# A change to a kernel

A Trainium2 kernel in Tile for eight cores. Each change is traced through the code before it is run; then its result is given, and at the end why.

## The inputs

From the reference program:

~~~python
kernel_name = 'mk_adaln_d1_jaxref_r2_58bae6'
_drawn_inputs = setup_float32
def setup_float32(seed: int=0):
    np.random.seed(seed)
    _w = jnp.asarray
    def _L0_attn_setup():
        import jax, jax.numpy as jnp
        import numpy as np
        B, T, D, H = (4, 512, 512, 16)
        key = jax.random.key(0)
        ks = jax.random.split(key, 7)
        x = jax.random.normal(ks[0], (B, T, D), dtype=jnp.float32)
        scale = 0.02
        Wq = jax.random.normal(ks[1], (D, D), dtype=jnp.float32) * scale
        Wk = jax.random.normal(ks[2], (D, D), dtype=jnp.float32) * scale
        Wv = jax.random.normal(ks[3], (D, D), dtype=jnp.float32) * scale
        bq = jax.random.normal(ks[4], (D,), dtype=jnp.float32) * scale
        bk = jax.random.normal(ks[5], (D,), dtype=jnp.float32) * scale
        bv = jax.random.normal(ks[6], (D,), dtype=jnp.float32) * scale
        temperature = jnp.ones((H, 1, 1), dtype=jnp.float32)
        return {'x': x, 'Wq': Wq, 'bq': bq, 'Wk': Wk, 'bk': bk, 'Wv': Wv, 'bv': bv, 'temperature': temperature}
    _L0_attn_in = _L0_attn_setup()
    def _L0_ffn_setup():
        import jax, jax.numpy as jnp
        import numpy as np
        CAPACITY_FACTOR = 0.5
        key = jax.random.key(0)
        ks = jax.random.split(key, 5)
        B, S, D, F = (4, 2048, 512, 2048)
        scale_in = 1.0 / np.sqrt(D)
        scale_ff = 1.0 / np.sqrt(F)
        return {'hidden_states': jax.random.normal(ks[0], (B, S, D), dtype=jnp.float32), 'w_router': jax.random.normal(ks[1], (D,), dtype=jnp.float32) * scale_in, 'W1': jax.random.normal(ks[2], (D, F), dtype=jnp.float32) * scale_in, 'b1': jnp.zeros((F,), dtype=jnp.float32), 'W2': jax.random.normal(ks[3], (F, D), dtype=jnp.float32) * scale_ff, 'b2': jnp.zeros((D,), dtype=jnp.float32)}
    _L0_ffn_in = _L0_ffn_setup()
    _L0_c = _w((lambda *s: np.random.randn(*s).astype(np.float32) * 0.05)(8, 512))
    _L0_wmod = _w((lambda *s: np.random.randn(*s).astype(np.float32) * 0.05)(512, 6 * 512) * 512 ** (-0.5))
    _d = {'L0_attn_x': _L0_attn_in['x'], 'L0_attn_Wq': _L0_attn_in['Wq'], 'L0_attn_bq': _L0_attn_in['bq'], 'L0_attn_Wk': _L0_attn_in['Wk'], 'L0_attn_bk': _L0_attn_in['bk'], 'L0_attn_Wv': _L0_attn_in['Wv'], 'L0_attn_bv': _L0_attn_in['bv'], 'L0_attn_temperature': _L0_attn_in['temperature'], 'L0_ffn_w_router': _L0_ffn_in['w_router'], 'L0_ffn_W1': _L0_ffn_in['W1'], 'L0_ffn_b1': _L0_ffn_in['b1'], 'L0_ffn_W2': _L0_ffn_in['W2'], 'L0_ffn_b2': _L0_ffn_in['b2'], 'L0_c': _L0_c, 'L0_wmod': _L0_wmod}
    _x0 = _d['L0_attn_x']
    _d['L0_attn_x'] = jax.random.normal(jax.random.fold_in(jax.random.key(0), 1), (8, 1024, 512), dtype=_x0.dtype)
    del _x0
    return _d
def setup_float32(seed=0):
    import zlib
    import numpy as np
    out = dict(_drawn_inputs(seed))
    spreads = {'L0_attn_temperature': (1.0, 0.6), 'L0_ffn_b1': (0.0, 0.8), 'L0_ffn_b2': (0.0, 0.711)}
    factors = {'L0_attn_Wq': 6.634,
     'L0_attn_bq': 8.0,
     'L0_attn_Wk': 7.442,
     'L0_attn_bk': 8.0,
     'L0_attn_Wv': 7.631,
     'L0_attn_bv': 8.0}
    for name, (base, spread) in spreads.items():
        noise = np.random.default_rng([zlib.crc32(name.encode()), seed]).standard_normal(out[name].shape)
        drawn = base * np.exp(spread * noise) if base else spread * noise
        out[name] = jnp.asarray(drawn.astype(out[name].dtype))
    for name, factor in factors.items():
        out[name] = (out[name] * factor).astype(out[name].dtype)
    return out
def setup_inputs():
    return {k: jnp.asarray(v).astype(jnp.bfloat16) for k, v in setup_float32(0).items()}
~~~

## The kernel

This version passes the check below.

~~~python
from concourse import mybir
import concourse.bass as bass
from concourse.mybir import AluOpType as Op, ActivationFunctionType as AF, AxisListType as AX, EngineType as ET
F32 = mybir.dt.float32
BF = mybir.dt.bfloat16
F16 = mybir.dt.float16
NB, H, DH, T, D, F = 8, 16, 32, 1024, 512, 2048
ALL8 = [list(range(8))]
def input_shard_spec():
    ax = ("core_a", "core_b", "hbm")
    return {
        "L0_attn_x": (None, ax, None),
        "L0_attn_temperature": (ax, None, None),
    }
def kernel(tc, ins, outs):
    with (
        tc.sbuf_pool(name="const", bufs=1) as cp,
        tc.sbuf_pool(name="b1", bufs=1) as b1,
        tc.sbuf_pool(name="b2", bufs=2) as b2,
        tc.sbuf_pool(name="b3", bufs=3) as b3,
        tc.sbuf_pool(name="b5", bufs=5) as b5,
        tc.sbuf_pool(name="ep", bufs=22) as ep,
        tc.sbuf_pool(name="st", bufs=8) as st,
        tc.psum_pool(name="ps", bufs=3) as ps,
        tc.psum_pool(name="pm", bufs=1) as pm,
        tc.tile_pool(name="dr", bufs=1, space=bass.MemoryType.DRAM) as dr,
        tc.tile_pool(name="dr2", bufs=2, space=bass.MemoryType.DRAM) as dr2,
    ):
        Body(tc, tc.nc, ins, outs[0], cp, b1, b2, b3, b5, ep, st, ps, pm, dr, dr2).run()
class Thread:
    def __init__(self, gen):
        self.gen, self.tag = gen, None
class Body:
    def __init__(self, tc, nc, ins, out, cp, b1, b2, b3, b5, ep, st, ps, pm, dr, dr2):
        self.__dict__.update(locals())
        self.X = ins["L0_attn_x"]
    def free(self, kind):
        self.lock[kind] = None
    def advance(self, t):
        tag = next(t.gen, "end")
        if tag == "end":
            self.threads.remove(t)
        t.tag = tag
    def step(self):
        for t in list(self.threads):
            if t.tag is None:
                self.advance(t)
        for kind in (("mf", "mp") if self.last == "mp" else ("mp", "mf")):
            for t in self.threads:
                if t.tag == kind and self.lock[kind] in (None, t):
                    self.lock[kind] = t
                    self.last = kind
                    self.advance(t)
                    return
    def spawn(self, gen):
        t = Thread(gen)
        self.threads.append(t)
    def bank(self, kind, dt=F32, shape=(128, 512)):
        return self.pm.tile(list(shape), dt, name=kind)
    def load_wmod(self, s):
        t = self.b3.tile([128, 4, D], BF, name="wm")
        self.nc.sync.dma_start(t[:], self.ins["L0_wmod"][:, s * D:(s + 1) * D].rearrange("(k p) n -> p k n", p=128))
        self.wmod[s] = t
    def setup(self):
        nc, cp, ins = self.nc, self.cp, self.ins
        sy = nc.sync
        cc = cp.tile([8, D], BF, name="cc")
        sy.dma_start(cc[:], ins["L0_c"][:, :])
        self.load_x(0)
        self.load_wmod(1)
        self.load_wmod(0)
        self.W = {}
        for n in ("Wk", "Wv", "Wq"):
            t = cp.tile([128, 4, D], BF, name=n)
            sy.dma_start(t[:], ins["L0_attn_" + n][:, :].rearrange("(k p) n -> p k n", p=128))
            self.W[n] = t
        tb = cp.tile([128, 2], BF, name="tb")
        nc.scalar.dma_start(tb[:], ins["L0_attn_temperature"][:, :, :].rearrange("h a b -> (h a b)").partition_broadcast(128))
        bk = cp.tile([128, D], BF, name="bk")
        nc.scalar.dma_start(bk[:], ins["L0_attn_bk"][:].partition_broadcast(128))
        idf = self.idf = cp.tile([128, 128], F32, name="idf")
        nc.gpsimd.memset(idf[:], 0.0)
        nc.gpsimd.affine_select(out=idf[:], in_=idf[:], compare_op=Op.not_equal, fill=1.0, base=0,
                                pattern=[[-1, 128]], channel_multiplier=1)
        self.idb = cp.tile([32, 32], BF, name="idb")
        nc.vector.tensor_copy(self.idb[:], idf[0:32, 0:32])
        self.idh = cp.tile([128, 128], F16, name="idh")
        nc.vector.tensor_copy(self.idh[:], idf[:])
        self.mhalf = cp.tile([128, 1], F32, name="mhalf")
        nc.gpsimd.memset(self.mhalf[:], -0.5)
        self.ones_b = cp.tile([128, 128], BF, name="ones_b")
        nc.gpsimd.memset(self.ones_b[:], 1.0)
        self.ones_f = cp.tile([128, 128], F32, name="ones_f")
        nc.gpsimd.memset(self.ones_f[:], 1.0)
        self.bm = cp.tile([128, 3, D], BF, name="bm")
        nc.gpsimd.memset(self.bm[:], 0.0)
        for i, n in enumerate(("L0_attn_bv", "L0_ffn_b2", "L0_attn_bq")):
            nc.scalar.dma_start(self.bm[0:1, i, :], ins[n][:].unsqueeze(0))
        self.tmp = cp.tile([128, 1], F32, name="tmp")
        for q in range(0, 128, 32):
            nc.gpsimd.tensor_copy(self.tmp[q:q + 32, :], tb[q:q + 32, (q // 32) % 2:(q // 32) % 2 + 1])
        self.bkt = cp.tile([128, D], F32, name="bkt")
        nc.gpsimd.tensor_scalar(self.bkt[:], bk[:], self.tmp[:], None, Op.mult)
        pt = self.bank("mf", BF, (128, 4, 8))
        for k in range(4):
            nc.tensor.transpose(pt[:, k, :], cc[:, k * 128:(k + 1) * 128], self.idb[0:8, 0:8])
        th = cp.tile([128, 4, 8], F32, name="th")
        nc.scalar.activation(th[:], pt[:], AF.Tanh, scale=0.5)
        c32 = cp.tile([128, 4, 8], F32, name="c32")
        nc.vector.tensor_scalar(c32[:], pt[:], 0.5, None, Op.mult)
        sil = cp.tile([128, 4, 8], F32, name="sil")
        nc.vector.scalar_tensor_tensor(sil[:], th[:], 1.0, c32[:], Op.add, Op.mult)
        cT = self.cT = cp.tile([128, 4, 2, 8], F16, name="cT")
        nc.vector.tensor_copy(cT[:, :, 0, :], sil[:])
        nc.vector.tensor_tensor(cT[:, :, 1, :], sil[:], cT[:, :, 0, :], Op.subtract)
        mv, rs = self.stats(self.xt[0][:])
        xn = self.b1.tile([128, D], F32, name="xn")
        nc.vector.tensor_scalar(xn[:], self.xt[0][:], mv[:, 0:1], rs[:], Op.subtract, Op.mult)
        P0 = self.ps.tile([128, 2, 512], F32, name="S")
        for s in (1, 0):
            for k in range(4):
                nc.tensor.matmul(P0[:, s, :], cT[:, k, 0, 0:1].broadcast_to([128, 128]), self.wmod[s][:, k, :],
                                 start=(k == 0), stop=(k == 3))
        xm = self.b1.tile([128, D], F32, name="xm")
        nc.vector.scalar_tensor_tensor(xm[:], P0[:, 1, :], 1.0, xn[:], Op.add, Op.mult)
        h0 = self.b2.tile([128, D], F16, name="h16")
        nc.vector.tensor_tensor(h0[:], xm[:], P0[:, 0, :], Op.add)
        return h0
    def setup2(self):
        nc, cp, ins = self.nc, self.cp, self.ins
        sy = nc.sync
        self.modd = self.dr.tile([8, 6 * D], F16, name="modd")
        self.load_wmod(2)
        brow = cp.tile([20, 128], BF, name="brow")
        todo = [1, 0, 2, 3, 4, 5]
        for i, s in enumerate(todo):
            yield "mf"
            p = self.bank("mf")
            parts = (0, 1) if s in (2, 5) else (0,)
            for k in range(4):
                for v in parts:
                    nc.tensor.matmul(p[0:8, :], self.cT[:, k, v, :], self.wmod[s][:, k, :],
                                     start=(k == 0 and v == 0), stop=(k == 3 and v == parts[-1]))
            if i + 3 < 6:
                self.load_wmod(todo[i + 3])
            yield None
            r = self.b2.tile([8, D], F16, name="modr")
            if s in (1, 4):
                nc.vector.tensor_scalar(r[:], p[0:8, :], 1.0, None, Op.add)
            elif s in (2, 5):
                ab = self.b1.tile([8, D], F32, name="mab")
                sg = self.b1.tile([8, D], F32, name="msg")
                nc.scalar.activation(ab[:], p[0:8, :], AF.Abs, scale=2.0)
                nc.vector.tensor_scalar(sg[:], p[0:8, :], 0.0, -0.5, Op.is_ge, Op.add)
                nc.vector.scalar_tensor_tensor(r[:], ab[:], 0.5, sg[:], Op.max, Op.mult)
            else:
                nc.scalar.activation(r[:], p[0:8, :], AF.Copy)
            self.free("mf")
            sy.dma_start(self.modd[:, s * D:(s + 1) * D], r[:])
            self.mod_ready += 1
            if i == 1:
                sy.dma_start(brow[0:16, :], ins["L0_ffn_b1"][:].rearrange("(f p) -> f p", p=128))
                sy.dma_start(brow[16:20, :], ins["L0_ffn_w_router"][:].rearrange("(f p) -> f p", p=128))
            if i == 4:
                self.W1 = cp.tile([128, 4, F], BF, name="W1")
                sy.dma_start(self.W1[:], ins["L0_ffn_W1"][:, :].rearrange("(k p) n -> p k n", p=128))
        yield "mf"
        p = self.bank("mf", BF, (128, 20))
        nc.tensor.transpose(p[:], brow[:], self.idb[0:20, 0:20])
        yield None
        self.bc = cp.tile([128, 20], BF, name="bc")
        nc.vector.tensor_copy(self.bc[:], p[:])
        self.free("mf")
        io = cp.tile([128, 8], F32, name="io")
        nc.gpsimd.iota(io[0:64, :], pattern=[[128, 8]], base=0, channel_multiplier=2, allow_small_or_imprecise_dtypes=True)
        nc.gpsimd.iota(io[64:128, :], pattern=[[128, 8]], base=1, channel_multiplier=2, allow_small_or_imprecise_dtypes=True)
        self.tie = cp.tile([128, 1], F32, name="tie")
        pid = nc.gpsimd.partition_id()
        nc.gpsimd.tensor_scalar(self.tie[:], io[:, bass.ds(pid, 1)], -1e-7, None, Op.mult)
        self.W2 = cp.tile([128, 16, D], BF, name="W2")
        sy.dma_start(self.W2[:], ins["L0_ffn_W2"][:, :].rearrange("(k p) n -> p k n", p=128))
        self.w_ready = True
    def load_x(self, b):
        t = self.b3.tile([128, D], BF, name="xt")
        for a in range(2):
            self.nc.sync.dma_start(t[a * 64:(a + 1) * 64, :],
                                   self.X[b, :, :].rearrange("(q a) c -> a q c", a=2)[a])
        self.xt[b] = t
    def load_mod(self, b, part):
        lo, hi = ((0, 2), (2, 5), (5, 6))[part]
        t = (self.b5 if part == 2 else self.b2).tile([128, hi - lo, D], F16, name=f"mod{part}")
        self.nc.sync.dma_start(t[:], self.modd[b, lo * D:hi * D].rearrange("(s c) -> s c", c=D).partition_broadcast(128))
        return t
    def stats(self, src):
        nc, st = self.nc, self.st
        s6 = st.tile([128, 6], F32, name="s6")
        mv = st.tile([128, 2], F32, name="mv")
        rs = st.tile([128, 1], F32, name="rs")
        nc.vector.bn_stats(s6[:], src)
        nc.vector.bn_aggr(mv[:], s6[:])
        nc.gpsimd.tensor_scalar(rs[:], mv[:, 1:2], 1e-5, None, Op.add)
        nc.gpsimd.tensor_tensor(rs[:], rs[:], self.mhalf[:], Op.pow)
        return mv, rs
    def norm(self, src, mv, rs, scale, shift, pool, name, fast=False):
        nc = self.nc
        eng = nc.vector if fast else nc.gpsimd
        xn = self.b1.tile([128, D], F32, name="xn")
        eng.tensor_scalar(xn[:], src, mv[:, 0:1], rs[:], Op.subtract, Op.mult)
        xm = self.b1.tile([128, D], F32, name="xm")
        eng.tensor_tensor(xm[:], xn[:], scale, Op.mult)
        h = pool.tile([128, D], F16, name=name)
        eng.tensor_tensor(h[:], xm[:], shift, Op.add)
        return h
    def transposes(self, h):
        p = self.bank("mp", F16, (128, 4, 128))
        for k in range(4):
            self.nc.tensor.transpose(p[:, k, :], h[:, k * 128:(k + 1) * 128], self.idh[:])
        return p
    def prologue(self, b, h=None):
        nc = self.nc
        if b + 1 < NB:
            self.load_x(b + 1)
        if h is None:
            while self.mod_ready < 2:
                yield None
            xt = self.xt[b]
            m = self.load_mod(b, 0)
            mv, rs = self.stats(xt[:])
            yield None
            h = self.norm(xt[:], mv, rs, m[:, 1, :], m[:, 0, :], self.b2, "h16")
            for _ in range(3):
                yield None
        yield "mp"
        p = self.transposes(h)
        yield None
        hT = self.b2.tile([128, 4, 128], F16, name="hT")
        nc.scalar.activation(hT[:], p[:], AF.Copy)
        self.free("mp")
        yield "mp"
        p = self.bank("mp")
        for k in range(4):
            nc.tensor.matmul(p[:], hT[:, k, :], self.W["Wk"][:, k, :], start=(k == 0), stop=(k == 3))
        yield None
        K = self.b2.tile([128, D], F16, name="K")
        nc.vector.scalar_tensor_tensor(K[:], p[:], self.tmp[:], self.bkt[:], Op.mult, Op.add)
        self.free("mp")
        K2 = self.b2.tile([128, D], F16, name="K2")
        nc.sync.dma_start(K2[64:128, :], K[0:64, :])
        nc.sync.dma_start(K2[0:64, :], K[64:128, :])
        yield "mp"
        p = self.bank("mp")
        for k in range(4):
            nc.tensor.matmul(p[:], hT[:, k, :], self.W["Wv"][:, k, :], start=(k == 0), stop=False)
        nc.tensor.matmul(p[:], self.ones_b[:], self.bm[:, 0, :], start=False, stop=True)
        yield None
        V = self.b2.tile([128, D], F16, name="V")
        nc.scalar.activation(V[:], p[:], AF.Copy)
        self.free("mp")
        self.blk[b] = dict(K=K, K2=K2, V=V)
        yield "mp"
        p = self.bank("mp", F32, (128, 4, 128))
        for j in range(4):
            for k in range(4):
                nc.tensor.matmul(p[:, j, :], self.W["Wq"][:, k, j * 128:(j + 1) * 128], hT[:, k, :],
                                 start=(k == 0), stop=False)
            nc.tensor.matmul(p[:, j, :], self.bm[:, 2, j * 128:(j + 1) * 128], self.ones_b[:],
                             start=False, stop=True)
        yield None
        qT = self.b2.tile([128, 4, 128], BF, name="qT")
        nc.scalar.activation(qT[:], p[:], AF.Copy)
        self.free("mp")
        self.blk[b]["qT"] = qT
    def s_mm(self, g):
        nc = self.nc
        b, i = divmod(g, 16)
        a, j, h = i // 8, (i // 2) % 4, i % 2
        B = self.blk[b]
        S = self.ps.tile([128, 2, 512], F32, name="S")
        for sh in range(2):
            src = B["K"] if sh == a else B["K2"]
            q = sh * 64 + h * 32
            nc.tensor.matmul(S[:, sh, :], src[q:q + 32, j * 128:(j + 1) * 128], B["V"][q:q + 32, :],
                             start=True, stop=True, tile_position=(q, 0))
        self.S[g] = S
    def s_max(self, g):
        m = self.st.tile([128, 1], F32, name="mx")
        self.nc.vector.tensor_reduce(m[:], self.S[g][:], AX.XY, Op.max, negate=True)
        self.mx[g] = m
    def s_exp(self, g):
        b, i = divmod(g, 16)
        if i == 0:
            self.Z[b] = self.b2.tile([128, 16], F32, name="Z")
            self.E[b] = []
        e = self.ep.tile([128, 2, 512], BF, name="e")
        self.nc.scalar.activation(e[:].rearrange("p a b -> p (a b)"), self.S[g][:].rearrange("p a b -> p (a b)"), AF.Exp,
                                  bias=self.mx[g][:], accum_out=self.Z[b][:, i:i + 1])
        self.E[b].append(e)
        del self.S[g], self.mx[g]
    def epilogue(self, b):
        nc = self.nc
        fast = b == NB - 1
        B, Z, E = self.blk[b], self.Z[b], self.E[b]
        rz = self.b2.tile([128, 16], F32, name="rz")
        nc.vector.reciprocal(rz[:], Z[:])
        qz = self.b2.tile([128, 2, 4, 2, 32], BF, name="qz")
        for a in range(2):
            for h in range(2):
                nc.gpsimd.tensor_tensor(
                    qz[:, a, :, h, :], B["qT"][:, :, a * 64 + h * 32:a * 64 + h * 32 + 32],
                    rz[:].rearrange("p (a j h) -> p a j h", a=2, j=4)[:, a, :, h].unsqueeze(2).broadcast_to([128, 4, 32]), Op.mult)
        while self.mod_ready < 6:
            yield None
        M = self.load_mod(b, 1)
        gb = self.load_mod(b, 2)[:, 0, :]
        yield None
        yield "mp"
        p = self.bank("mp")
        for a in range(2):
            for j in range(4):
                for h in range(2):
                    for sh in range(2):
                        q = sh * 64 + h * 32
                        nc.tensor.matmul(p[q:q + 32, :], qz[:, a, j, h, :], E[a * 8 + j * 2 + h][:, sh, :],
                                         start=(a == 0 and j == 0), stop=(a == 1 and j == 3), tile_position=(0, q))
            yield "mp" if a == 0 else None
        t = self.b1.tile([128, D], F32, name="agt")
        nc.vector.tensor_tensor(t[:], p[:], M[:, 0, :], Op.mult)
        self.free("mp")
        x2 = self.b5.tile([128, D], F32, name="x2")
        (nc.vector if fast else nc.gpsimd).tensor_tensor(x2[:], t[:], self.xt[b][:], Op.add)
        yield None
        if not fast:
            yield None
        mv, rs = self.stats(x2[:])
        yield None
        h = self.norm(x2[:], mv, rs, M[:, 2, :], M[:, 1, :], self.b5, "h2", fast)
        if not fast:
            for _ in range(3):
                yield None
        yield "mp"
        p = self.transposes(h)
        yield None
        h2T = self.b3.tile([128, 4, 128], F16, name="h2T")
        nc.scalar.activation(h2T[:], p[:], AF.Copy)
        self.free("mp")
        B.update(h2T=h2T, h2=h, x2=x2, gb=gb)
        yield "mp"
        p = self.bank("mp")
        for k in range(4):
            nc.tensor.matmul(p[:, 0:1], h2T[:, k, :], self.bc[:, 16 + k:17 + k], start=(k == 0), stop=(k == 3))
        yield None
        sc = self.st.tile([128, 1], F32, name="sc")
        nc.vector.tensor_tensor(sc[:], p[:, 0:1], self.tie[:], Op.add)
        nsc = self.st.tile([128, 1], F32, name="nsc")
        nc.gpsimd.tensor_scalar(nsc[:], sc[:], -1.0, None, Op.mult)
        dg = self.b1.tile([128, 128], F32, name="dg")
        nc.gpsimd.tensor_scalar(dg[:], self.idf[:], sc[:], None, Op.mult)
        yield None
        yield "mp"
        nc.tensor.matmul(p[:, 128:256], self.ones_f[:], dg[:], start=True, stop=True)
        yield None
        row = self.b1.tile([1, 128], F32, name="row")
        nc.scalar.activation(row[:], p[0:1, 128:256], AF.Copy)
        self.free("mp")
        sig = self.st.tile([128, 1], F32, name="sig")
        nc.scalar.activation(sig[:], sc[:], AF.Tanh, scale=0.5)
        rows = self.dr2.tile([1, 8, 128], F32, name="rows")
        with self.tc.collective(replica_groups=ALL8, shared_outs=[rows[:]], sems=1) as cc:
            inc = cc.remote_dma_broadcast_einops(rows[:], row[:], remote_sem=cc.sems[0], repeat="R p f -> S p R f")
            cc.wait_inc(cc.sems[0], inc, acquire=[rows[:]])
        rb = self.b1.tile([128, 8 * 128], F32, name="rb")
        nc.sync.dma_start(rb[:], rows[0, :, :].rearrange("r f -> (r f)").partition_broadcast(128))
        for _ in range(8):
            yield None
        sm = self.st.tile([128, 1], F32, name="sm")
        junk = self.b1.tile([128, 8 * 128], BF, name="junk")
        nc.scalar.activation(junk[:], rb[:], AF.Sign, bias=nsc[:], accum_out=sm[:])
        yield None
        ct = self.st.tile([128, 1], F32, name="ct")
        nc.vector.tensor_scalar(ct[:], sm[:], 0.0, 0.5, Op.is_lt, Op.mult)
        coef = self.st.tile([128, 1], F32, name="coef")
        nc.vector.scalar_tensor_tensor(coef[:], sig[:], 1.0, ct[:], Op.add, Op.mult)
        B["coef"] = coef
    def ff1(self, b, gelu):
        nc = self.nc
        while "h2T" not in self.blk[b]:
            yield None
        h2T = self.blk[b]["h2T"]
        g = self.b2.tile([128, 16, 128], F16, name="g")
        self.blk[b]["g"] = g
        for u in range(4):
            yield "mf"
            p = self.bank("mf", F32, (128, 4, 128))
            for f in range(4):
                for k in range(4):
                    nc.tensor.matmul(p[:, f, :], self.W1[:, k, (u * 4 + f) * 128:(u * 4 + f + 1) * 128], h2T[:, k, :],
                                     start=(k == 0), stop=(k == 3))
            yield None
            nc.vector.tensor_tensor(g[:, u * 4:u * 4 + 4, :], p[:],
                                    self.bc[:, u * 4:u * 4 + 4].unsqueeze(2).broadcast_to([128, 4, 128]), Op.add)
            self.free("mf")
            if gelu:
                nc.scalar.activation(g[:, u * 4:u * 4 + 4, :], g[:, u * 4:u * 4 + 4, :], AF.Gelu_apprx_tanh)
    def ff2(self, b):
        nc = self.nc
        B = self.blk[b]
        yield "mf"
        p = self.bank("mf")
        for u in range(4):
            for f in range(u * 4, u * 4 + 4):
                nc.tensor.matmul(p[:], B["g"][:, f, :], self.W2[:, f, :], start=(f == 0), stop=False)
            if u < 3:
                yield "mf"
        nc.tensor.matmul(p[:], self.ones_b[:], self.bm[:, 1, :], start=False, stop=True)
        yield None
        while "coef" not in B:
            yield None
        fast = b == NB - 1
        eng = nc.vector if fast else nc.gpsimd
        w = self.b1.tile([128, D], F32, name="w")
        nc.vector.scalar_tensor_tensor(w[:], p[:], B["coef"][:], B["h2"][:], Op.mult, Op.add)
        self.free("mf")
        w2 = self.b1.tile([128, D], F32, name="w2")
        eng.tensor_tensor(w2[:], w[:], B["gb"], Op.mult)
        fin = self.b2.tile([128, D], BF, name="fin")
        eng.tensor_tensor(fin[:], w2[:], B["x2"][:], Op.add)
        self.send(b, fin)
    def send(self, b, fin):
        ev = self.b1.tile([128, 8, D], BF, name="ev")
        with self.tc.collective(replica_groups=ALL8, shared_outs=[ev[:]], sems=1) as cc:
            inc = cc.remote_dma_broadcast_einops(ev[:], fin[:], remote_sem=cc.sems[0], repeat="R p f -> S p R f")
            cc.wait_inc(cc.sems[0], inc, acquire=[ev[:]])
        for a in range(2):
            self.nc.sync.dma_start(self.out[b, :, :].rearrange("(r q a) c -> a q r c", r=8, a=2)[a],
                                   ev[a * 64:(a + 1) * 64, :, :])
    def ffn(self):
        nc = self.nc
        while not self.w_ready:
            yield None
        for grp in ((0, 1), (2, 3), (4, 5), (6,), (7,)):
            tail = len(grp) == 1
            for b in grp:
                while b not in self.blk:
                    yield None
                yield from self.ff1(b, tail)
            if not tail:
                yield None
                for b in grp:
                    g = self.blk[b]["g"][:].rearrange("p f t -> p (f t)")
                    nc.scalar.activation(g, g, AF.Gelu_apprx_tanh)
            for b in grp:
                yield from self.ff2(b)
    def run(self):
        self.blk, self.S, self.mx, self.Z, self.E, self.xt, self.wmod = {}, {}, {}, {}, {}, {}, {}
        self.threads, self.lock, self.last = [], {"mp": None, "mf": None}, "mp"
        self.mod_ready, self.w_ready = 0, False
        with self.tc.manual_schedule(engines={ET.PE, ET.Activation, ET.DVE}):
            h0 = self.setup()
            t0 = Thread(self.prologue(0, h0))
            self.threads.append(t0)
            while 0 not in self.blk:
                self.step()
            self.spawn(self.setup2())
            self.spawn(self.ffn())
            self.main()
    def main(self):
        N = NB * 16
        self.s_mm(0)
        self.s_mm(1)
        self.s_max(0)
        for g in range(N):
            b, i = divmod(g, 16)
            if i == 0:
                if b > 0:
                    self.spawn(self.epilogue(b - 1))
                if b + 1 < NB:
                    self.spawn(self.prologue(b + 1))
            if g + 1 < N:
                self.s_max(g + 1)
            self.s_exp(g)
            if g + 2 < N:
                self.s_mm(g + 2)
            self.step()
        self.spawn(self.epilogue(NB - 1))
        while self.threads:
            self.step()
~~~

## The check

Each version is built for the chip and then run in the instruction-level simulator with its race detector on. The run must end, and the outputs must be finite and agree with the reference within bounds. A version can fail by a data race, a semaphore race, a deadlock, NaN or inf, wrong values, a read of memory that it has not written, or a refusal by the build. The simulator fills memory that was never written with NaN and refuses most reads of bytes that still belong to an earlier tile. Tile gives a tile its slot at its first write; tiles of one tag take their slots in the order in which the code first writes them, while other ready work may be reordered; a deadlock over slots is found when the kernel is built. The race detector takes semaphore waits and drains, with what follows from them, as order. Queue order serves between TensorE's matmuls and transposes, except in the row-tile case below; on another engine it does not order a compute instruction's write after an earlier compute instruction's read, whatever the distance. It also counts as data races, when nothing orders them, two engines on one PSUM bank and 32-partition quadrant, reads included; two matmuls from different row tiles of one tiling mode into one bank and quadrant; and two Pool instructions in which different Q7 cores both read or both write the same 16 partitions, the cores being counted from each operand's start partition. A wait on an engine's compute instruction covers its earlier compute instructions. Most reads of SBUF or PSUM bytes last written under another tensor's name are refused, padding included.

## Change 1, to the kernel above

~~~diff
--- before.py
+++ after.py
@@ -18,6 +18,7 @@
         tc.sbuf_pool(name="b1", bufs=1) as b1,
         tc.sbuf_pool(name="b2", bufs=2) as b2,
         tc.sbuf_pool(name="b3", bufs=3) as b3,
+        tc.sbuf_pool(name="b4", bufs=4) as b4,
         tc.sbuf_pool(name="b5", bufs=5) as b5,
         tc.sbuf_pool(name="ep", bufs=22) as ep,
         tc.sbuf_pool(name="st", bufs=8) as st,
@@ -26,12 +27,12 @@
         tc.tile_pool(name="dr", bufs=1, space=bass.MemoryType.DRAM) as dr,
         tc.tile_pool(name="dr2", bufs=2, space=bass.MemoryType.DRAM) as dr2,
     ):
-        Body(tc, tc.nc, ins, outs[0], cp, b1, b2, b3, b5, ep, st, ps, pm, dr, dr2).run()
+        Body(tc, tc.nc, ins, outs[0], cp, b1, b2, b3, b4, b5, ep, st, ps, pm, dr, dr2).run()
 class Thread:
     def __init__(self, gen):
-        self.gen, self.tag = gen, None
+        self.gen, self.tag, self.bank = gen, None, None
 class Body:
-    def __init__(self, tc, nc, ins, out, cp, b1, b2, b3, b5, ep, st, ps, pm, dr, dr2):
+    def __init__(self, tc, nc, ins, out, cp, b1, b2, b3, b4, b5, ep, st, ps, pm, dr, dr2):
         self.__dict__.update(locals())
         self.X = ins["L0_attn_x"]
     def free(self, kind):
@@ -41,20 +42,33 @@
         if tag == "end":
             self.threads.remove(t)
         t.tag = tag
-    def step(self):
+    def lights(self):
         for t in list(self.threads):
             if t.tag is None:
                 self.advance(t)
-        for kind in (("mf", "mp") if self.last == "mp" else ("mp", "mf")):
-            for t in self.threads:
-                if t.tag == kind and self.lock[kind] in (None, t):
-                    self.lock[kind] = t
-                    self.last = kind
-                    self.advance(t)
-                    return
-    def spawn(self, gen):
+    def pick(self, kind):
+        for t in sorted(self.threads, key=lambda t: t.pri):
+            tag = (t.tag or "").rstrip("-")
+            if tag in (kind, "any") and self.lock[kind] in (None, t):
+                self.lock[kind] = t
+                t.bank = kind
+                cost = 0.3 if t.tag.endswith("-") else 1.0
+                self.advance(t)
+                return cost
+        return 0
+    def units(self, budget=2.0):
+        while budget > 0:
+            c = self.pick("mp")
+            budget -= c
+            d = self.pick("mf") if budget > 0 else 0
+            budget -= d
+            if not c and not d:
+                return
+    def spawn(self, gen, pri=1):
         t = Thread(gen)
+        t.pri = pri
         self.threads.append(t)
+        return t
     def bank(self, kind, dt=F32, shape=(128, 512)):
         return self.pm.tile(list(shape), dt, name=kind)
     def load_wmod(self, s):
@@ -74,6 +88,12 @@
             t = cp.tile([128, 4, D], BF, name=n)
             sy.dma_start(t[:], ins["L0_attn_" + n][:, :].rearrange("(k p) n -> p k n", p=128))
             self.W[n] = t
+        self.bm = cp.tile([128, 3, D], BF, name="bm")
+        nc.gpsimd.memset(self.bm[:], 0.0)
+        for i, n in enumerate(("L0_attn_bv", "L0_ffn_b2", "L0_attn_bq")):
+            sy.dma_start(self.bm[0:1, i, :], ins[n][:].unsqueeze(0))
+        self.load_x(1)
+        self.load_wmod(2)
         tb = cp.tile([128, 2], BF, name="tb")
         nc.scalar.dma_start(tb[:], ins["L0_attn_temperature"][:, :, :].rearrange("h a b -> (h a b)").partition_broadcast(128))
         bk = cp.tile([128, D], BF, name="bk")
@@ -92,10 +112,6 @@
         nc.gpsimd.memset(self.ones_b[:], 1.0)
         self.ones_f = cp.tile([128, 128], F32, name="ones_f")
         nc.gpsimd.memset(self.ones_f[:], 1.0)
-        self.bm = cp.tile([128, 3, D], BF, name="bm")
-        nc.gpsimd.memset(self.bm[:], 0.0)
-        for i, n in enumerate(("L0_attn_bv", "L0_ffn_b2", "L0_attn_bq")):
-            nc.scalar.dma_start(self.bm[0:1, i, :], ins[n][:].unsqueeze(0))
         self.tmp = cp.tile([128, 1], F32, name="tmp")
         for q in range(0, 128, 32):
             nc.gpsimd.tensor_copy(self.tmp[q:q + 32, :], tb[q:q + 32, (q // 32) % 2:(q // 32) % 2 + 1])
@@ -104,6 +120,11 @@
         pt = self.bank("mf", BF, (128, 4, 8))
         for k in range(4):
             nc.tensor.transpose(pt[:, k, :], cc[:, k * 128:(k + 1) * 128], self.idb[0:8, 0:8])
+        P0 = self.ps.tile([128, 2, 512], F32, name="S")
+        warm = cp.tile([128, 512], BF, name="warm")
+        nc.vector.memset(warm[:], 0.0)
+        for _ in range(8):
+            nc.tensor.matmul(P0[:, 0, :], warm[:, 0:128], warm[:], start=True, stop=True)
         th = cp.tile([128, 4, 8], F32, name="th")
         nc.scalar.activation(th[:], pt[:], AF.Tanh, scale=0.5)
         c32 = cp.tile([128, 4, 8], F32, name="c32")
@@ -116,21 +137,21 @@
         mv, rs = self.stats(self.xt[0][:])
         xn = self.b1.tile([128, D], F32, name="xn")
         nc.vector.tensor_scalar(xn[:], self.xt[0][:], mv[:, 0:1], rs[:], Op.subtract, Op.mult)
-        P0 = self.ps.tile([128, 2, 512], F32, name="S")
         for s in (1, 0):
-            for k in range(4):
-                nc.tensor.matmul(P0[:, s, :], cT[:, k, 0, 0:1].broadcast_to([128, 128]), self.wmod[s][:, k, :],
-                                 start=(k == 0), stop=(k == 3))
+            self.mod_bcast(P0[:, s, :], 0, s)
         xm = self.b1.tile([128, D], F32, name="xm")
         nc.vector.scalar_tensor_tensor(xm[:], P0[:, 1, :], 1.0, xn[:], Op.add, Op.mult)
         h0 = self.b2.tile([128, D], F16, name="h16")
         nc.vector.tensor_tensor(h0[:], xm[:], P0[:, 0, :], Op.add)
         return h0
+    def mod_bcast(self, p, b, s):
+        for k in range(4):
+            self.nc.tensor.matmul(p, self.cT[:, k, 0, b:b + 1].broadcast_to([128, 128]), self.wmod[s][:, k, :],
+                                  start=(k == 0), stop=(k == 3))
     def setup2(self):
         nc, cp, ins = self.nc, self.cp, self.ins
         sy = nc.sync
         self.modd = self.dr.tile([8, 6 * D], F16, name="modd")
-        self.load_wmod(2)
         brow = cp.tile([20, 128], BF, name="brow")
         todo = [1, 0, 2, 3, 4, 5]
         for i, s in enumerate(todo):
@@ -141,8 +162,6 @@
                 for v in parts:
                     nc.tensor.matmul(p[0:8, :], self.cT[:, k, v, :], self.wmod[s][:, k, :],
                                      start=(k == 0 and v == 0), stop=(k == 3 and v == parts[-1]))
-            if i + 3 < 6:
-                self.load_wmod(todo[i + 3])
             yield None
             r = self.b2.tile([8, D], F16, name="modr")
             if s in (1, 4):
@@ -158,6 +177,11 @@
             self.free("mf")
             sy.dma_start(self.modd[:, s * D:(s + 1) * D], r[:])
             self.mod_ready += 1
+            if s in (0, 1):
+                while not self.mod1_done:
+                    yield None
+            if i + 3 < 6:
+                self.load_wmod(todo[i + 3])
             if i == 1:
                 sy.dma_start(brow[0:16, :], ins["L0_ffn_b1"][:].rearrange("(f p) -> f p", p=128))
                 sy.dma_start(brow[16:20, :], ins["L0_ffn_w_router"][:].rearrange("(f p) -> f p", p=128))
@@ -172,16 +196,19 @@
         nc.vector.tensor_copy(self.bc[:], p[:])
         self.free("mf")
         io = cp.tile([128, 8], F32, name="io")
-        nc.gpsimd.iota(io[0:64, :], pattern=[[128, 8]], base=0, channel_multiplier=2, allow_small_or_imprecise_dtypes=True)
-        nc.gpsimd.iota(io[64:128, :], pattern=[[128, 8]], base=1, channel_multiplier=2, allow_small_or_imprecise_dtypes=True)
-        self.tie = cp.tile([128, 1], F32, name="tie")
+        nc.gpsimd.iota(io[:], pattern=[[128, 8]], base=0, channel_multiplier=0, allow_small_or_imprecise_dtypes=True)
+        self.tie = cp.tile([128, 128], F32, name="tie")
+        nc.gpsimd.iota(self.tie[:], pattern=[[1, 2], [2, 64]], base=0, channel_multiplier=0,
+                       allow_small_or_imprecise_dtypes=True)
+        ioc = cp.tile([128, 1], F32, name="ioc")
         pid = nc.gpsimd.partition_id()
-        nc.gpsimd.tensor_scalar(self.tie[:], io[:, bass.ds(pid, 1)], -1e-7, None, Op.mult)
+        nc.gpsimd.tensor_scalar(ioc[:], io[:, bass.ds(pid, 1)], 1.0, None, Op.mult)
+        nc.gpsimd.tensor_scalar(self.tie[:], self.tie[:], ioc[:], -1e-7, Op.add, Op.mult)
         self.W2 = cp.tile([128, 16, D], BF, name="W2")
         sy.dma_start(self.W2[:], ins["L0_ffn_W2"][:, :].rearrange("(k p) n -> p k n", p=128))
         self.w_ready = True
     def load_x(self, b):
-        t = self.b3.tile([128, D], BF, name="xt")
+        t = self.b4.tile([128, D], BF, name="xt")
         for a in range(2):
             self.nc.sync.dma_start(t[a * 64:(a + 1) * 64, :],
                                    self.X[b, :, :].rearrange("(q a) c -> a q c", a=2)[a])
@@ -218,9 +245,27 @@
         return p
     def prologue(self, b, h=None):
         nc = self.nc
-        if b + 1 < NB:
-            self.load_x(b + 1)
-        if h is None:
+        if b == 1:
+            xt = self.xt[1]
+            mv, rs = self.stats(xt[:])
+            xn = self.b1.tile([128, D], F32, name="xn")
+            nc.vector.tensor_scalar(xn[:], xt[:], mv[:, 0:1], rs[:], Op.subtract, Op.mult)
+            yield "mp"
+            p = self.bank("mp")
+            self.mod_bcast(p[:], 1, 1)
+            yield None
+            xm = self.b1.tile([128, D], F32, name="xm")
+            nc.vector.scalar_tensor_tensor(xm[:], p[:], 1.0, xn[:], Op.add, Op.mult)
+            self.free("mp")
+            yield "mp"
+            p = self.bank("mp")
+            self.mod_bcast(p[:], 1, 0)
+            yield None
+            h = self.b2.tile([128, D], F16, name="h16")
+            nc.vector.tensor_tensor(h[:], xm[:], p[:], Op.add)
+            self.free("mp")
+            self.mod1_done = True
+        elif b > 1:
             while self.mod_ready < 2:
                 yield None
             xt = self.xt[b]
@@ -228,9 +273,11 @@
             mv, rs = self.stats(xt[:])
             yield None
             h = self.norm(xt[:], mv, rs, m[:, 1, :], m[:, 0, :], self.b2, "h16")
-            for _ in range(3):
+            for _ in range(2):
                 yield None
-        yield "mp"
+        if b + 2 < NB and b > 0 or b == 0:
+            self.load_x(b + 2)
+        yield "mp-"
         p = self.transposes(h)
         yield None
         hT = self.b2.tile([128, 4, 128], F16, name="hT")
@@ -245,8 +292,16 @@
         nc.vector.scalar_tensor_tensor(K[:], p[:], self.tmp[:], self.bkt[:], Op.mult, Op.add)
         self.free("mp")
         K2 = self.b2.tile([128, D], F16, name="K2")
-        nc.sync.dma_start(K2[64:128, :], K[0:64, :])
-        nc.sync.dma_start(K2[0:64, :], K[64:128, :])
+        if b == 0:
+            p = self.ps.tile([128, 2, 512], F32, name="S")[:, 0, :]
+            for k in range(4):
+                for a in range(2):
+                    nc.tensor.matmul(p[a * 64:a * 64 + 64, :], hT[:, k, 64 - a * 64:128 - a * 64], self.W["Wk"][:, k, :],
+                                     start=(k == 0), stop=(k == 3), tile_position=(0, a * 64))
+            nc.vector.scalar_tensor_tensor(K2[:], p, self.tmp[:], self.bkt[:], Op.mult, Op.add)
+        else:
+            nc.sync.dma_start(K2[64:128, :], K[0:64, :])
+            nc.sync.dma_start(K2[0:64, :], K[64:128, :])
         yield "mp"
         p = self.bank("mp")
         for k in range(4):
@@ -312,7 +367,8 @@
             yield None
         M = self.load_mod(b, 1)
         gb = self.load_mod(b, 2)[:, 0, :]
-        yield None
+        if not fast:
+            yield None
         yield "mp"
         p = self.bank("mp")
         for a in range(2):
@@ -328,49 +384,47 @@
         self.free("mp")
         x2 = self.b5.tile([128, D], F32, name="x2")
         (nc.vector if fast else nc.gpsimd).tensor_tensor(x2[:], t[:], self.xt[b][:], Op.add)
-        yield None
         if not fast:
             yield None
         mv, rs = self.stats(x2[:])
-        yield None
+        if not fast:
+            yield None
         h = self.norm(x2[:], mv, rs, M[:, 2, :], M[:, 1, :], self.b5, "h2", fast)
         if not fast:
-            for _ in range(3):
-                yield None
-        yield "mp"
+            yield None
+        yield "mp-"
         p = self.transposes(h)
         yield None
         h2T = self.b3.tile([128, 4, 128], F16, name="h2T")
         nc.scalar.activation(h2T[:], p[:], AF.Copy)
         self.free("mp")
         B.update(h2T=h2T, h2=h, x2=x2, gb=gb)
-        yield "mp"
+        yield "mp-"
         p = self.bank("mp")
         for k in range(4):
-            nc.tensor.matmul(p[:, 0:1], h2T[:, k, :], self.bc[:, 16 + k:17 + k], start=(k == 0), stop=(k == 3))
-        yield None
+            nc.tensor.matmul(p[:, 0:128], self.bc[:, 16 + k:17 + k].broadcast_to([128, 128]), h2T[:, k, :],
+                             start=(k == 0), stop=(k == 3))
+        yield None
+        st = self.b1.tile([128, 128], F32, name="sct")
+        nc.vector.tensor_tensor(st[:], p[:, 0:128], self.tie[:], Op.add)
+        self.free("mp")
         sc = self.st.tile([128, 1], F32, name="sc")
-        nc.vector.tensor_tensor(sc[:], p[:, 0:1], self.tie[:], Op.add)
+        dg = self.b1.tile([128, 128], F32, name="dg")
+        nc.vector.tensor_tensor_reduce(dg[:], st[:], self.idf[:], 1.0, 0.0, Op.mult, Op.add, sc[:])
         nsc = self.st.tile([128, 1], F32, name="nsc")
         nc.gpsimd.tensor_scalar(nsc[:], sc[:], -1.0, None, Op.mult)
-        dg = self.b1.tile([128, 128], F32, name="dg")
-        nc.gpsimd.tensor_scalar(dg[:], self.idf[:], sc[:], None, Op.mult)
-        yield None
-        yield "mp"
-        nc.tensor.matmul(p[:, 128:256], self.ones_f[:], dg[:], start=True, stop=True)
-        yield None
-        row = self.b1.tile([1, 128], F32, name="row")
-        nc.scalar.activation(row[:], p[0:1, 128:256], AF.Copy)
-        self.free("mp")
         sig = self.st.tile([128, 1], F32, name="sig")
-        nc.scalar.activation(sig[:], sc[:], AF.Tanh, scale=0.5)
         rows = self.dr2.tile([1, 8, 128], F32, name="rows")
         with self.tc.collective(replica_groups=ALL8, shared_outs=[rows[:]], sems=1) as cc:
-            inc = cc.remote_dma_broadcast_einops(rows[:], row[:], remote_sem=cc.sems[0], repeat="R p f -> S p R f")
+            inc = cc.remote_dma_broadcast_einops(rows[:], st[0:1, :], remote_sem=cc.sems[0], repeat="R p f -> S p R f")
             cc.wait_inc(cc.sems[0], inc, acquire=[rows[:]])
+        yield None
+        nc.scalar.activation(sig[:], sc[:], AF.Tanh, scale=0.5)
+        yield None
+        yield None
         rb = self.b1.tile([128, 8 * 128], F32, name="rb")
         nc.sync.dma_start(rb[:], rows[0, :, :].rearrange("r f -> (r f)").partition_broadcast(128))
-        for _ in range(8):
+        for _ in range(2):
             yield None
         sm = self.st.tile([128, 1], F32, name="sm")
         junk = self.b1.tile([128, 8 * 128], BF, name="junk")
@@ -388,19 +442,28 @@
         h2T = self.blk[b]["h2T"]
         g = self.b2.tile([128, 16, 128], F16, name="g")
         self.blk[b]["g"] = g
+        def evac(u, p, kind):
+            nc.vector.tensor_tensor(g[:, u * 4:u * 4 + 4, :], p[:],
+                                    self.bc[:, u * 4:u * 4 + 4].unsqueeze(2).broadcast_to([128, 4, 128]), Op.add)
+            self.free(kind)
+            if gelu:
+                nc.scalar.activation(g[:, u * 4:u * 4 + 4, :], g[:, u * 4:u * 4 + 4, :], AF.Gelu_apprx_tanh)
+        pend = []
         for u in range(4):
-            yield "mf"
-            p = self.bank("mf", F32, (128, 4, 128))
+            yield "any" if not pend else ("mf" if pend[0][2] == "mp" else "mp")
+            kind = self.ft.bank
+            p = self.bank(kind, F32, (128, 4, 128))
             for f in range(4):
                 for k in range(4):
                     nc.tensor.matmul(p[:, f, :], self.W1[:, k, (u * 4 + f) * 128:(u * 4 + f + 1) * 128], h2T[:, k, :],
                                      start=(k == 0), stop=(k == 3))
-            yield None
-            nc.vector.tensor_tensor(g[:, u * 4:u * 4 + 4, :], p[:],
-                                    self.bc[:, u * 4:u * 4 + 4].unsqueeze(2).broadcast_to([128, 4, 128]), Op.add)
-            self.free("mf")
-            if gelu:
-                nc.scalar.activation(g[:, u * 4:u * 4 + 4, :], g[:, u * 4:u * 4 + 4, :], AF.Gelu_apprx_tanh)
+            pend.append((u, p, kind))
+            if self.extra and len(pend) < 2 and u < 3:
+                continue
+            yield None
+            for e in pend:
+                evac(*e)
+            pend = []
     def ff2(self, b):
         nc = self.nc
         B = self.blk[b]
@@ -430,6 +493,10 @@
         with self.tc.collective(replica_groups=ALL8, shared_outs=[ev[:]], sems=1) as cc:
             inc = cc.remote_dma_broadcast_einops(ev[:], fin[:], remote_sem=cc.sems[0], repeat="R p f -> S p R f")
             cc.wait_inc(cc.sems[0], inc, acquire=[ev[:]])
+        self.spawn(self.write(b, ev))
+    def write(self, b, ev):
+        for _ in range(4):
+            yield None
         for a in range(2):
             self.nc.sync.dma_start(self.out[b, :, :].rearrange("(r q a) c -> a q r c", r=8, a=2)[a],
                                    ev[a * 64:(a + 1) * 64, :, :])
@@ -452,35 +519,46 @@
                 yield from self.ff2(b)
     def run(self):
         self.blk, self.S, self.mx, self.Z, self.E, self.xt, self.wmod = {}, {}, {}, {}, {}, {}, {}
-        self.threads, self.lock, self.last = [], {"mp": None, "mf": None}, "mp"
-        self.mod_ready, self.w_ready = 0, False
-        with self.tc.manual_schedule(engines={ET.PE, ET.Activation, ET.DVE}):
+        self.threads, self.lock, self.extra = [], {"mp": None, "mf": None}, False
+        self.mod_ready, self.w_ready, self.mod1_done = 0, False, False
+        with self.tc.manual_schedule(engines={ET.PE, ET.Activation, ET.DVE, ET.SP}):
             h0 = self.setup()
-            t0 = Thread(self.prologue(0, h0))
-            self.threads.append(t0)
+            self.spawn(self.prologue(0, h0))
             while 0 not in self.blk:
-                self.step()
-            self.spawn(self.setup2())
-            self.spawn(self.ffn())
+                self.lights()
+                self.units(0.5)
+            self.spawn(self.prologue(1))
+            self.spawn(self.setup2(), 2)
+            self.ft = self.spawn(self.ffn(), 3)
             self.main()
     def main(self):
-        N = NB * 16
+        N = NB * 8
         self.s_mm(0)
         self.s_mm(1)
         self.s_max(0)
-        for g in range(N):
-            b, i = divmod(g, 16)
-            if i == 0:
-                if b > 0:
-                    self.spawn(self.epilogue(b - 1))
-                if b + 1 < NB:
-                    self.spawn(self.prologue(b + 1))
-            if g + 1 < N:
-                self.s_max(g + 1)
-            self.s_exp(g)
-            if g + 2 < N:
-                self.s_mm(g + 2)
-            self.step()
+        self.s_exp(0)
+        self.s_max(1)
+        for k in range(N):
+            b, i = divmod(k, 8)
+            if i == 0 and b > 0:
+                self.spawn(self.epilogue(b - 1), 0)
+            if i == 4 and b + 2 < NB:
+                self.spawn(self.prologue(b + 2))
+            last = k == N - 1
+            if not last:
+                while (k + 1) // 8 not in self.blk:
+                    self.lights()
+                    self.units(1.0)
+                self.s_mm(2 * k + 2)
+                self.s_mm(2 * k + 3)
+            self.s_exp(2 * k + 1)
+            self.lights()
+            self.units()
+            if not last:
+                self.s_max(2 * k + 2)
+                self.s_exp(2 * k + 2)
+                self.s_max(2 * k + 3)
         self.spawn(self.epilogue(NB - 1))
         while self.threads:
-            self.step()
+            self.lights()
+            self.units(1.0)
~~~

### Trace

1. Hunks in order.
 - A new pool `b4` (4 slots). Threads get `bank` and `pri`.
 - `step` is replaced by `lights`, `pick` and `units`, which give costed turns on `mp`/`mf`.
 - `setup`: `bm` moves and loads on `sy`; `load_x(1)` and `load_wmod(2)` come early; eight warm matmuls go into `P0` (tag `S`); `mod_bcast` is factored out.
 - `setup2`: the wmod reloads move after `mod1_done`; `tie` becomes [128,128].
 - `load_x`: tag `xt` moves from 3 to 4 slots.
 - `prologue`: a special path for b == 1; `load_x(b + 2)` follows the norm; for b == 0, K2 comes from PE in an `S` tile.
 - `epilogue`: fewer yields; scores are broadcast by PE into `p[:, 0:128]`; `sct`, `dg` and `tensor_tensor_reduce` are used; `row` is gone.
 - `ff1`: either bank, with `evac`. `send`: output DMAs move to a thread `write`.
 - `run`: ET.SP joins `manual_schedule`. `main`: 64 trips of two groups; prologue(b+2) is spawned at i == 4.

2. Warm matmuls. `nc.vector.memset(warm[:], 0.0)` precedes them in code, and `P0[:, 0, :]` is later overwritten by `mod_bcast(..., 0, 0)` with start at k == 0. `P0`'s reads follow in `xm` and `h0`. PSUM holds 3 × 2 banks for `S` plus `mf` and `mp`, 8 banks in all. Closed by `start=(k == 0)`.

3. K2 by PE for b == 0. For a=0, `hT[:, k, 64:128]` gives columns 64..127 of `hT` on partitions 0..63; for a=1, `hT[:, k, 0:64]` lands on 64..127. The two interleaved groups share a bank but not quadrants, and the Trainium skill's PSUM page says groups in different quadrants of one bank are independent. Both use row 0, so they are not different row tiles. `tmp` has period 64, from `(q // 32) % 2`, so the per-partition scale and `bkt` also fit the swapped halves.

4. wmod slots (3). Tiles 1, 0, 2 fill them. `load_wmod(3)` takes wmod[1]'s slot, whose last reader is `self.mod_bcast(p[:], 1, 1)`. The line `while not self.mod1_done` puts that read ahead of the reload in code. The same holds for wmod[0]; wmod[2] is read only by `setup2`. No wait points forwards here.

5. Scores. lhsT is the router column broadcast to 128 columns and rhs is `h2T`, so every partition holds all 128 scores. `tie` has index a + 2q at free position a*64+q, plus 128·core, times -1e-7, which matches the former per-partition numbers. `sc` is the diagonal: one nonzero product plus zeros. `st[0:1, :]` is written by the add before the broadcast reads it. Values close.

6. `ff1` banks. With `self.extra` False throughout, `pend` has one entry at each yield; `kind = self.ft.bank` is set in `pick` before `advance`. `self.ft` is assigned before `main` runs anything. Closed by `t.bank = kind`.

7. SP order. `manual_schedule(engines={ET.PE, ET.Activation, ET.DVE, ET.SP})` now keeps the DMAs on `nc.sync` in code order. Question: does any SP DMA wait for a slot whose release depends on an SP DMA later in code? Traced below are `xt` (4 slots) and `ev` (1 slot).

8. `xt`, by hand. Loads in code order: xt0 and xt1 in `setup`, xt2 in prologue(0), xt3 in prologue(1), xt4 in prologue(2), xt5 in prologue(3). With four slots xt4 needs xt0's slot and xt5 needs xt1's. The last reader of xt[b] is the epilogue's `tensor_tensor(x2[:], t[:], self.xt[b][:], Op.add)`, so xt5's DMA waits for epilogue(1)'s `x2`.

9. When each is emitted. Prologue(3) is spawned by `if i == 4 and b + 2 < NB` at b = 1, k = 12. By then blk 1 exists (needed at k = 7). Is `mod_ready` at least 2? If prologue(2) has passed that loop, yes, and trip k = 15 cannot leave its `while (k + 1) // 8 not in self.blk` before blk 2 exists, so `setup2` has done both by then at the latest. In the ordinary case:
 - lights k=12: `load_mod(3, 0)`, stats, `yield None`.
 - lights k=13: `norm`, first yield of `range(2)`.
 - lights k=14: second yield.
 - lights k=15: `self.load_x(b + 2)`, that is xt5, then "mp-".

 Epilogue(1) is spawned at `if i == 0 and b > 0` with b = 2, at k = 16. Its `M = self.load_mod(b, 1)` is therefore emitted after xt5's DMA, on the same SP queue.

10. Could a late `mod_ready` move this order for b = 3? Then prologue(2) itself would be late, and the same pattern would repeat at later blocks, where nothing delays it: prologue(4) is spawned at k = 20 and loads xt6 at k = 23, while xt2's reader, epilogue(2), is spawned at k = 24. prologue(5) has k = 31 against 32. The order is fixed by the constants: three yields after i == 4 reach i == 7, one trip short of the epilogue's spawn.

11. The cycle. SP holds xt5's DMA until xt1 is released. That release needs epilogue(1)'s `x2`, on Pool. `x2` reads `t`, which is `nc.vector.tensor_tensor(t[:], p[:], M[:, 0, :], Op.mult)`. `M` is filled by `self.nc.sync.dma_start(t[:], self.modd[...])` in `load_mod`, behind xt5's DMA on SP. Nothing else frees an `xt` slot: xt1, xt2, xt3 and xt4 all await their epilogues. Each edge is forced, so neither Pool's freedom to reorder nor a fast DMA breaks it. In the earlier kernel `load_x(b + 1)` with 3 slots reused xt[b-2], whose epilogue was spawned a whole block before, and SP was not held to code order.

12. `ev`. A `write` thread emits its DMAs five lights after `send`, while the next block's four `mf` units can bring the next `send` by the fourth. The next broadcast then precedes the read of the old `ev` in code. No printed line names the engine that issues that broadcast. Step 11 does not depend on it.

13. Weighing. Data paths of the router, K2, warm-up and wmod close. The `xt` cycle is certain on every schedule that keeps SP in code order, and is met when slots are assigned. The `ev` order is only possible trouble and comes later. A residual doubt is whether the builder accepts `tensor_tensor_reduce` and the two-dimensional iota pattern on a flat output, which no printed line settles. The forecast is a deadlock over the `xt` slots, found at the build.

Verdict before the run: it deadlocks (chance of passing: 5 in 100).

### Result

The version deadlocked.

~~~text
concourse.bass_interp.DeadlockException: Deadlock detected!
Tile xt_570 (needed by I-571, InstDMACopy from kernel.py::213) is waiting for a slot of tag 'xt' (without tag= or offset=, a tile's tag is its name) of pool 'b4' (bufs=4); all of that tag's slots are held by xt_132, xt_150, xt_227, xt_368.
Tile mp_696 (needed by I-697, InstMatmult from kernel.py::308) is waiting for a slot of tag 'mp' (without tag= or offset=, a tile's tag is its name) of pool 'pm' (bufs=1); all of that tag's slots are held by mp_645.
If the tiles on a line above must be live at the same time, raise bufs= for their tag or give some of them another tag.
Core 0, ins I-572, InstDMACopy from kernel.py::213 deadlocked waiting for instruction I-571, InstDMACopy from kernel.py::213 to start in instruction I-572
Core 0, ins I-607, InstDMACopy from kernel.py::208 deadlocked waiting for instruction I-572, InstDMACopy from kernel.py::213 to start in instruction I-607
Core 0, ins I-618, InstDMACopy from kernel.py::219 deadlocked waiting for instruction I-607, InstDMACopy from kernel.py::208 to start in instruction I-618
Core 0, ins I-620, InstDMACopy from kernel.py::219 deadlocked waiting for instruction I-618, InstDMACopy from kernel.py::219 to start in instruction I-620
Core 0, ins I-643, InstDMACopy from kernel.py::303 deadlocked waiting for instruction I-620, InstDMACopy from kernel.py::219 to start in instruction I-643
Core 0, ins I-644, InstDMACopy from kernel.py::304 deadlocked waiting for instruction I-643, InstDMACopy from kernel.py::303 to start in instruction I-644
Core 0, ins I-693, InstTensorTensor from kernel.py::383 deadlocked waiting for instruction I-618, InstDMACopy from kernel.py::219 to complete in instruction I-693
Core 0, ins I-695, InstTensorTensor from kernel.py::386 deadlocked waiting for instruction I-693, InstTensorTensor from kernel.py::383 to complete in instruction I-695
[cut]
~~~

## Trying a fix

Steps 7 to 11 hold in mechanism, but the first tile stuck is xt4, one block earlier. `xt_570` is it; `xt_132`, `xt_150`, `xt_227`, `xt_368` are xt0 to xt3. Prologue(2), spawned at k = 4, emits `load_x(4)` (I-571, I-572) at k = 7. Epilogue(0), spawned at k = 8, emits `load_mod` (I-618, I-620) behind it on SP; `t` (I-693) needs I-618, and `x2` (I-695) frees xt0. `ET.SP` with `load_x(b + 2)` sets it off; the message is cut. A slot's last reader must precede its next load in code. Loading xt[b + 4] right after `x2` supplies that without more SBUF, unlike a fifth slot. `ev` has the same slip: send(1) comes before write(0)'s reads, so each send must first flush the pending write.

~~~diff
--- before.py
+++ after.py
@@ -276,5 +276,5 @@
             for _ in range(2):
                 yield None
-        if b + 2 < NB and b > 0 or b == 0:
+        if b < 2:
             self.load_x(b + 2)
         yield "mp-"
@@ -385,4 +385,6 @@
         x2 = self.b5.tile([128, D], F32, name="x2")
         (nc.vector if fast else nc.gpsimd).tensor_tensor(x2[:], t[:], self.xt[b][:], Op.add)
+        if b + 4 < NB:
+            self.load_x(b + 4)
         if not fast:
             yield None
@@ -490,12 +492,20 @@
         self.send(b, fin)
     def send(self, b, fin):
+        for o in list(self.evs):
+            self.flush(o)
         ev = self.b1.tile([128, 8, D], BF, name="ev")
         with self.tc.collective(replica_groups=ALL8, shared_outs=[ev[:]], sems=1) as cc:
             inc = cc.remote_dma_broadcast_einops(ev[:], fin[:], remote_sem=cc.sems[0], repeat="R p f -> S p R f")
             cc.wait_inc(cc.sems[0], inc, acquire=[ev[:]])
-        self.spawn(self.write(b, ev))
-    def write(self, b, ev):
+        self.evs[b] = ev
+        self.spawn(self.write(b))
+    def write(self, b):
         for _ in range(4):
             yield None
+        self.flush(b)
+    def flush(self, b):
+        ev = self.evs.pop(b, None)
+        if ev is None:
+            return
         for a in range(2):
             self.nc.sync.dma_start(self.out[b, :, :].rearrange("(r q a) c -> a q r c", r=8, a=2)[a],
@@ -522,4 +532,5 @@
         self.threads, self.lock, self.extra = [], {"mp": None, "mf": None}, False
         self.mod_ready, self.w_ready, self.mod1_done = 0, False, False
+        self.evs = {}
         with self.tc.manual_schedule(engines={ET.PE, ET.Activation, ET.DVE, ET.SP}):
             h0 = self.setup()
~~~

Every `xt` and `ev` reuse now follows its last reader in code, so SP waits only backwards. xt4 is emitted about k = 10 and prologue(4) first reads it at k = 20, so the dictionary entry exists in time. K, `qT`, `e`, `gb` and `rb` reuses count out backwards as well, and no SBUF is added. The remaining risk is a fault in the new score path, which the deadlock may have hidden. Chance of passing: 80 in 100.

The patched version passed the check.

The run confirms the build orders without a deadlock and the check passes; the patched version was not run on a chip. The patch cures the `xt` fault: x4 and the later loads now follow, in code, the `x2` that frees their slot. The rule before the patch, "A slot's last reader must precede its next load in code", is stricter than needed: a last reader that comes later in code does no harm where it needs nothing held behind that load. "so each send must first flush the pending write" is unproven: no message names `ev`. The flush may add unneeded order.

## Why change 1 failed

The deciding rule is that, with SP kept in code order, the last reader of a slot must not depend on an SP DMA emitted after the load that reuses the slot. It comes from the order of first writes that the check states and from the message's chain of "to start" waits.

Before the change, SP was not under `manual_schedule`, so `load_mod` could go ahead of a load that waited for its slot. A late `mod_ready` would not have helped: x4's load follows three `lights` after it reaches 2, and epilogue(0) needs 6.

On a chip. The build stops while the instructions are being ordered, so no program exists and nothing reaches a chip.

The trace in hindsight. Steps 7 to 11 found the true mechanism, one block late.

Step 11, "SP holds xt5's DMA until xt1 is released", is false: x4 is held first. Its "xt1, xt2, xt3 and xt4 all await" is false too: the holders are x0 to x3.

Step 11 also says the old reuse had an epilogue "spawned a whole block before". There epilogue(b-2) was spawned just ahead of prologue(b): `main` spawned `self.epilogue(b - 1)` and `self.prologue(b + 1)` in the same trip. There SP was also not under `manual_schedule`.

Step 4 calls `self.mod_bcast(p[:], 1, 1)` the last reader of wmod[1], which is false: `units` picks "mp" before "mf", so `setup2`'s own matmuls read wmod[1] after it, and wmod[0] likewise. Those reads also stand ahead of the reloads, so the step's conclusion holds.

Step 6 says that `pend` has one entry at each yield. That is true at `yield None` only; at the yield of "any" it is empty. The step's conclusion holds.

Step 13's doubts about `tensor_tensor_reduce` and the iota pattern are settled: the patched version keeps both and passed. No message names `ev`, whose order step 12 questions. The patched version changes that order, so its pass does not show that the order was a fault.

To carry over. When an engine that issues loads is put under `manual_schedule`, check for each prefetch whether the last reader of the slot it reuses needs a DMA emitted later on that same queue, starting with the first load past the slot count.
